# A change to a kernel

A Trainium2 kernel in raw Bass. Each change is traced through the code before it is run; then its result is given, and at the end why.

## The inputs

From the reference program:

~~~python
kernel_name = 'mk_gnn_resnorm_d1_gnn_r8_0db782'
_drawn_inputs = setup_inputs
def setup_inputs(seed: int=0):
    np.random.seed(seed)
    _w = jnp.asarray
    def _rec_inputs():
        import jax
        import jax.numpy as jnp
        _gk = jax.random.key(seed)
        x = -0.0001006 + 1 * jax.random.normal(jax.random.fold_in(_gk, 1), (6250, 96), jnp.float32)
        src = jax.random.randint(jax.random.fold_in(_gk, 2), (100000,), 0, 6250, jnp.int32)
        dst = jax.random.randint(jax.random.fold_in(_gk, 3), (100000,), 0, 6250, jnp.int32)
        _o = jnp.argsort(dst, stable=True)
        src = src[_o]
        dst = dst[_o]
        edge_attr_96 = 5.93493e-05 + 1.00006 * jax.random.normal(jax.random.fold_in(_gk, 11), (100000, 96), jnp.float32)
        return (x, src, dst, edge_attr_96)
    x, src, dst, edge_attr_96 = _rec_inputs()
    def _L0_gnn_setup():
        import jax, jax.numpy as jnp
        import numpy as np
        N_NODES = 6250
        N_EDGES = 100000
        IN_DIM = 96
        NUM_HEADS = 8
        HEAD_DIM = IN_DIM // NUM_HEADS
        key = jax.random.key(seed)
        ks = jax.random.split(key, 11)
        s = 1.0 / np.sqrt(IN_DIM)
        return {'x': jax.random.normal(ks[0], (N_NODES, IN_DIM), dtype=jnp.float32), 'edge_index': jax.random.randint(ks[1], (2, N_EDGES), 0, N_NODES, dtype=jnp.int64), 'edge_attr': jax.random.normal(ks[2], (N_EDGES, IN_DIM), dtype=jnp.float32), 'Wq': jax.random.normal(ks[3], (IN_DIM, IN_DIM), dtype=jnp.float32) * s, 'bq': jax.random.normal(ks[4], (IN_DIM,), dtype=jnp.float32) * s, 'Wk': jax.random.normal(ks[5], (IN_DIM, IN_DIM), dtype=jnp.float32) * s, 'bk': jax.random.normal(ks[6], (IN_DIM,), dtype=jnp.float32) * s, 'We': jax.random.normal(ks[7], (IN_DIM, IN_DIM), dtype=jnp.float32) * s, 'be': jax.random.normal(ks[8], (IN_DIM,), dtype=jnp.float32) * s, 'Wv': jax.random.normal(ks[9], (IN_DIM, IN_DIM), dtype=jnp.float32) * s, 'bv': jax.random.normal(ks[10], (IN_DIM,), dtype=jnp.float32) * s}
    _L0_gnn_all = _L0_gnn_setup()
    _L0_gnn_in = {k: v for k, v in _L0_gnn_all.items() if k in ('Wq', 'bq', 'Wk', 'bk', 'We', 'be', 'Wv', 'bv')}
    del _L0_gnn_all
    return {'x': x, 'src': src, 'dst': dst, 'edge_attr_96': edge_attr_96, 'L0_gnn_Wq': _L0_gnn_in['Wq'], 'L0_gnn_bq': _L0_gnn_in['bq'], 'L0_gnn_Wk': _L0_gnn_in['Wk'], 'L0_gnn_bk': _L0_gnn_in['bk'], 'L0_gnn_We': _L0_gnn_in['We'], 'L0_gnn_be': _L0_gnn_in['be'], 'L0_gnn_Wv': _L0_gnn_in['Wv'], 'L0_gnn_bv': _L0_gnn_in['bv']}
def setup_inputs(seed=0):
    import zlib
    import numpy as np
    out = dict(_drawn_inputs(seed))
    spreads = {}
    factors = {}
    for name, (base, spread) in spreads.items():
        noise = np.random.default_rng([zlib.crc32(name.encode()), seed]).standard_normal(out[name].shape)
        drawn = base * np.exp(spread * noise) if base else spread * noise
        out[name] = jnp.asarray(drawn.astype(out[name].dtype))
    for name, factor in factors.items():
        out[name] = (out[name] * factor).astype(out[name].dtype)
    return out
~~~

## The kernel

This version passes the check below. Parts that the changes do not touch are left out, as marked.

~~~python
import concourse.bass as bass
from concourse import mybir
from contextlib import ExitStack
P = 128
N = 6250
E = 100000
D = 96
H = 8
HD = D // H
DA = D + 1
T = 8
GE = T * P
NB = 96
TAIL_TILES = (8, 4, 2)
NG = NB + len(TAIL_TILES)
NW = -(-N // P)
NR = (NW + 1) * P
ML = D + H
EPS_Z = 1e-6
EPS_LN = 1e-5
U = 8
TURNS = NB // U
XG = 4
KV_CHUNKS = (4, 6, 10, 10, 8, 6, 4, 2)
Q_CHUNKS = (10, 10, 10, 10, 5, 5)
OT = NW
QB = 5
QW = 42
QR = 3 * QW
PW = QW
BG = 4
NBLK = NB // BG + 1
BC = 3
BW = BC * P
BT = 2 * BG
NX = NR + 4 * P
BLOCK_STEPS = 11
BLOCK_PLACES = {(0, 1): 0, (0, 2): 1, (0, 3): 2, (0, 4): 3, (0, 5): 4, (1, 0): 5, (1, 1): 6, (2, 0): 7, (2, 1): 8, (2, 2): 9,
                (2, 3): 10, (2, 4): 11}
PK, PT0 = 1, 4
PE_EDGES = (T - PT0) * P
OH, OH_FIRST = 14, 12
XP_CHUNKS = 5
OH_SHARE = 7
def chunked(sizes):
    return [(sum(sizes[:c]), size) for c, size in enumerate(sizes)]
def lap(r, k, ring):
    return (U // ring) * r + k // ring + 1
def gnn_program(nc, xT, ones, xrows, src, src_picked, dst_group, dst_tile, eaT, w_node, w_edge, out):
    f32, bf16, i32 = mybir.dt.float32, mybir.dt.bfloat16, mybir.dt.int32
    ALU, ACT, AX = mybir.AluOpType, mybir.ActivationFunctionType, mybir.AxisListType
    kv_table = nc.dram_tensor("kv_table", (NR, 2 * D), f32, kind="Internal").ap()
    q_table = nc.dram_tensor("q_table", (NR, 3 * D), bf16, kind="Internal").ap()
    rel_table = nc.dram_tensor("rel_table", (NG, GE), bf16, kind="Internal").ap()
    range_table = nc.dram_tensor("range_table", (2, NG, 2), f32, kind="Internal").ap()
    acc_table = nc.dram_tensor("acc_table", (NR, ML), f32, kind="Internal").ap()
    ctx = ExitStack()
    with ctx:
        def sb(name, shape, dt):
            return ctx.enter_context(nc.sbuf_tensor(name, shape, dt))
        def ps(name, shape, dt):
            return ctx.enter_context(nc.psum_tensor(name, shape, dt))
        sems = []
        def sem(name):
            sems.append(ctx.enter_context(nc.semaphore(name)))
            return sems[-1]
        wn = sb("wn", [DA, 3 * D], f32)
        we = sb("we", [DA, D], f32)
        xt = sb("xt", [P, NR], f32)
        kv = sb("kv", [P, U, T, 2 * D], f32)
        kv_stage = kv[:].rearrange("p s t f -> p (s t) f")[:, 0:NR // P]
        q_parts = sb("q_parts", [P, NR // P, 3, D], bf16)
        q_rest = sb("q_rest", [P, 2, QB, D], f32)
        blank = sb("blank", [P, BW], bf16)
        xg = sb("xg", [P, XG, T, D], f32)
# ... lines 76 to 93 left out
        node_id = sb("node_id", [P, 1], f32)
        node_row = sb("node_row", [P, P], f32)
        src_wide = sb("src_wide", [P, PE_EDGES], i32)
        src_short = sb("src_short", [P, PE_EDGES], mybir.dt.int16)
        node_of = sb("node_of", [P, NW], f32)
        onehot = xg[:].rearrange("p k t d -> p (k t d)").bitcast(bf16).rearrange("p (s e) -> p s e", e=PE_EDGES)
        x_nodes = xt[:, 0:NW * D].rearrange("p (t d) -> p t d", d=D)
        onehot_more = xt[:, NW * D:NW * D + (OH - OH_FIRST) * PE_EDGES // 2].bitcast(bf16).rearrange(
            "p (s e) -> p s e", e=PE_EDGES)
        x_edges = xt[0:DA, NR - PE_EDGES:NR]
        idx = sb("idx", [P, U, T], i32)
        ea = sb("ea", [DA, 2, GE], f32)
        rel = sb("rel", [P, 4, GE], bf16)
        qwin = sb("qwin", [P, 2, 2, D], bf16)
        pick = sb("pick", [P, 2, GE], bf16)
        place = sb("place", [P, 2, T, PW], f32)
# ... lines 110 to 125 left out
        psQ = ps("psQ", [P, 2, 512], f32)
        psA = ps("psA", [P, 512], f32)
        ps_pick = ps("ps_pick", [P, 512], f32)
        psI = ps("psI", [P, 512], f32)
        psW = ps("psW", [P, 512], f32)
        ps_ids = psI[:, 0:P]
        ps_wt = psW[:, 0:T * H]
        kv_banks = [psE[:, 0], psE[:, 1], psA[:], ps_pick[:]]
        turn_banks, conv_banks = [psE[:, 1], ps_pick[:], psQ[:, 0], psQ[:, 1]], [psA[:], psW[:, :]]
# ... lines 135 to 137 left out
        ids_made, ids_up, zero_set = sem("ids_made"), sem("ids_up"), sem("zero_set")
# ... lines 139 to 147 left out
        ea_in = [sem(f"ea_in{i}") for i in range(2)]
# ... lines 149 to 156 left out
        e_done, q_done, sum_done = sem("e_done"), sem("q_done"), sem("sum_done")
        pick_done, place_done = sem("pick_done"), sem("place_done")
        qk_done, qke_done, logit_done = sem("qk_done"), sem("qke_done"), sem("logit_done")
        clip_done, msg_done = sem("clip_done"), sem("msg_done")
        exp_done, wt_done = sem("exp_done"), sem("wt_done")
        last_root = sem("last_root")
        log_done, fin_done = sem("log_done"), sem("fin_done")
        x_in, x_hi, x_rest, x_mid, x_parts = sem("x_in"), sem("x_hi"), sem("x_rest"), sem("x_mid"), sem("x_parts")
        src_in, src_cast, oh_made, oh_used = sem("src_in"), sem("src_cast"), sem("oh_made"), sem("oh_used")
        picked_up, pconv_mm, pconv_up = sem("picked_up"), sem("pconv_mm"), sem("pconv_up")
        gathers_begun, stores_begun = sem("gathers_begun"), sem("stores_begun")
        def tiles(at):
            return TAIL_TILES[at - NB] if at >= NB else T
        def onehot_of(t):
            return onehot[:, t % OH] if t % OH < OH_FIRST else onehot_more[:, t % OH - OH_FIRST]
        def onehots(k):
            return range(OH_SHARE * (k - 1), OH_SHARE * k)
        def engine_turns(eng, body):
            for at in range(2 * U):
                body(at // U, at % U, at)
            with eng.Fori(2, TURNS - 1) as r:
                for k in range(U):
                    body(r, k, 2 * U + k)
            for at in range(NB - U, NG + 1):
                body(at // U, at % U, at)
        def edge_pass(first):
            def pooled(at):
                if not first or at < 2 * U or at % U != PK:
                    return tiles(at)
                return PT0 if at < NB else 0
            def load_rel(eng, r, k):
                eng.dma_start(rel[:, k % 4], rel_table[bass.ds(U * r + k, 1), :].broadcast_to([P, GE])
                              ).then_inc(rel_in[k % 4], 16)
            def load_idx(eng, g):
                eng.dma_start(idx[:, g % U], src[g]).then_inc(idx_in[g % U], 16)
            def load_ea(eng, r, k):
                eng.dma_start(ea[0:D, k % 2], eaT[bass.ds(U * r + k, 1)].rearrange("o d e -> (o d) e")
                              ).then_inc(ea_in[k % 2], 16)
            def load_windows(eng, r, k):
                _, bases = nc.values_load_multi_w_load_instructions(
                    qbase_int[0:1, bass.ds(2 * U * r + 2 * k, 2)], engines=[eng.engine], min_val=0, max_val=NR - QW)
                for h in range(2):
                    eng.dma_start(qwin[0:QR, k % 2, h],
                                  q_table[bass.ds(bases[h], QW), :].rearrange("p (s d) -> (p s) d", s=3)
                                  ).then_inc(qwin_in[k % 2], 16)
            with nc.Block() as block:
# ... lines 203 to 232 left out
                    def first_loads():
                        sp.wait_ge(rel_out, 16)
                        for g in range(3):
                            load_rel(sp, 0, g)
                        for g in range(2):
                            load_ea(sp, 0, g)
# ... lines 239 to 251 left out
                    def load_rows(q, half):
                        base = sp.value_load(block_int[0:1, bass.ds(q, 1)], min_val=0, max_val=NR - P)
                        sp.dma_start(xb[:, half].rearrange("p t d -> p (t d)"),
                                     xrows[bass.ds(base, BW), :].rearrange("(p t) d -> p (t d)", p=P)
                                     ).then_inc(xb_in[half], 16)
                    def store_rows(q, half, at):
                        base = sp.value_load(block_int[0:1, bass.ds(q, 1)], min_val=0, max_val=NR - P)
                        if at >= 2 * BG:
                            sp.wait_ge(ob_out, 16 * q)
                            sp.sem_inc(stores_begun, 1)
                        sp.wait_ge(fin_done, BC * q + BC)
                        sp.dma_start(out[bass.ds(base, BW), :].rearrange("(p t) d -> p (t d)", p=P),
                                     ob[:, half].rearrange("p t d -> p (t d)")).then_inc(ob_out, 16)
# ... lines 265 to 336 left out
                def _(pe):
# ... lines 338 to 366 left out
                    def to_edges_q(r, k, at):
                        g = U * r + k
                        pe.wait_ge(qwin_in[k % 2], 32 * lap(r, k, 2))
                        pe.wait_ge(pick_done, g + 1)
                        if at >= 1:
                            pe.wait_ge(qk_done, g)
                        for t in range(tiles(at)):
                            last = nc.tensor.matmul(
                                psQ[:, t % 2, t // 2 * D:(t // 2 + 1) * D],
                                pick[0:QR, k % 2, t * P:(t + 1) * P], qwin[0:QR, k % 2, t // (T // 2)],
                                start=True, stop=True)
                        last.then_inc(q_done, 1)
                    def to_edges_e(r, k, at):
                        g = U * r + k
                        pe.wait_ge(ea_in[k % 2], 16 * lap(r, k, 2))
                        if at >= 1:
                            pe.wait_ge(qke_done, g)
                        for t in range(tiles(at)):
                            last = nc.tensor.matmul(
                                psE[:, t % 2, t // 2 * D:(t // 2 + 1) * D],
                                ea[:, k % 2, t * P:(t + 1) * P], we[:], start=True, stop=True)
                        last.then_inc(e_done, 1)
                    def pick_nodes(r, k):
                        if k == 1:
                            pe.wait_ge(pconv_up, 2 * r - 1)
                        for t in onehots(k):
                            pe.wait_ge(oh_made, NW * r - NW + t + 1)
                            for s in range(3):
                                last = nc.tensor.matmul(ps_pick[0:D, 0:PE_EDGES], q_parts[:, t, s], onehot_of(t),
                                                        start=(t == 0 and s == 0), stop=(t == NW - 1 and s == 2))
                            last.then_inc(oh_used, 1)
                    def convert_picked(r, half):
                        if half == 0:
                            pe.wait_ge(picked_up, r - 1)
                        else:
                            pe.wait_ge(pconv_up, 2 * r - 2)
                        for j in range(2):
                            last = nc.tensor.matmul(ps_pick[:, j * 2 * D:(j + 1) * 2 * D],
                                                    x_edges[:, (2 * half + j) * P:(2 * half + j + 1) * P],
                                                    wn[:, 0:2 * D], start=True, stop=True)
                        last.then_inc(pconv_mm, 1)
                    def turn_block(q, half, chunks):
                        pe.wait_ge(block_up, q + 1)
                        nodes = accT[:, half, 0:chunks * P].rearrange("f (p t) -> f t p", t=chunks)
                        for t in range(chunks):
                            last = nc.tensor.transpose(psA[:, t * ML:(t + 1) * ML], nodes[:, t], identity[0:ML, 0:ML])
                        last.then_inc(block_turned, 1)
                    def block_offsets(q):
                        return nc.values_load_multi_w_load_instructions(
                            offsets_int[0:1, bass.ds((BT + 1) * q, BT + 1)], engines=[mybir.EngineType.PE],
                            min_val=0, max_val=BW - PW)[1]
                    at_offsets = []
                    def products(r, k, at):
# ... lines 420 to 422 left out
                        if first and BG <= at < NG and at % BG == 0:
                            turn_block(U // BG * r + k // BG - 1, 1 - k // BG, BC)
                        converts = first and k == 0 and 2 * U <= at <= NB
                        if converts:
                            convert_picked(r, 0)
                        if at + 1 < NG:
                            to_edges_q(r, k + 1, at + 1)
                        if converts:
                            convert_picked(r, 1)
                        if at + 1 < NG:
                            to_edges_e(r, k + 1, at + 1)
                        if first and k >= 1 and U <= at < NB:
                            pick_nodes(r, k)
                        if at < NG:
                            s = k % 2
                            pe.wait_ge(place_done, g + 1)
# ... lines 439 to 457 left out
                            last.then_inc(sum_done, 1)
                        if first and at == U - 1:
                            pe.wait_ge(x_parts, XP_CHUNKS)
                            pe.sem_inc(oh_used, 1)
                    if first:
                        pe.wait_ge(ids_up, 2)
                        for n in range(2 * XG):
                            pe.wait_ge(xg_in[n // 2], 16 * T)
# ... lines 466 to 471 left out
                        def convert(g):
                            turned_x = xt[0:DA, g * GE:(g + 1) * GE]
                            for b in range(T // 2):
                                n = T // 2 * g + b
                                if n >= 2:
                                    pe.wait_ge(conv_up, n - 1)
                                if b % 2 == 0:
                                    pe.wait_ge(turned_up, 2 * g + b // 2 + 1)
                                for j in range(2):
                                    last = nc.tensor.matmul(conv_banks[n % 2][:, j * 2 * D:(j + 1) * 2 * D],
                                                            turned_x[:, (2 * b + j) * P:(2 * b + j + 1) * P],
                                                            wn[:, 0:2 * D], start=True, stop=True)
                                last.then_inc(conv_mm, 1)
                        for g in range(XG - 1):
                            convert(g)
                        pe.wait_ge(turned_up, 2 * XG)
                    to_edges_e(0, 0, 0)
                    to_edges_q(0, 0, 0)
                    if first:
                        convert(XG - 1)
# ... lines 492 to 500 left out
                def _(act):
# ... lines 502 to 517 left out
                        def leading(n):
                            act.wait_ge(q_mm, n + 1)
                            nc.scalar.activation(
                                q_parts[:, n * QB:(n + 1) * QB, 0],
                                q_banks[n % 4][:, 0:QB * D].rearrange("p (j f) -> p j f", j=QB), ACT.Copy,
                                scale=float(HD) ** -0.5).then_inc(q_hi, 1)
# ... lines 524 to 545 left out
                    def x_chunk(tensor, c):
                        each = -(-NW // XP_CHUNKS)
                        return tensor[:, c * each:min(c * each + each, NW)]
                    def leading_x(c):
                        if c == 0:
                            act.wait_ge(q_out, 16 * len(Q_CHUNKS))
                            act.wait_ge(x_in, 16)
                        nc.scalar.activation(x_chunk(q_parts, c)[:, :, 0], x_chunk(x_nodes, c), ACT.Copy
                                             ).then_inc(x_hi, 1)
                    def middle_x(c):
                        act.wait_ge(x_rest, c + 1)
                        nc.scalar.activation(x_chunk(q_parts, c)[:, :, 1], x_chunk(x_nodes, c), ACT.Copy
                                             ).then_inc(x_mid, 1)
                    def keep_picked(r, half, at):
                        act.wait_ge(pconv_mm, 2 * r - 3 + half)
                        t0 = (PT0 if at < NB else 0) + 2 * half
                        nc.scalar.activation(
                            kv[:, PK, t0:t0 + 2],
                            ps_pick[:, 0:4 * D].rearrange("p (j f) -> p j f", j=2), ACT.Copy).then_inc(pconv_up, 1)
                    def block_rstd(q, count):
                        act.wait_ge(block_steps, BLOCK_STEPS * q + 7)
                        nc.scalar.activation(spread[:, 1, 0:count], spread[:, 0, 0:count], ACT.Ln).then_inc(log_done, 1)
                        act.wait_ge(log_done, q + 1)
                        nc.scalar.activation(spread[:, 2, 0:count], spread[:, 1, 0:count], ACT.Exp, scale=-0.5
                                             ).then_inc(block_root, 1)
                    def weights(r, k, at):
# ... lines 572 to 574 left out
                        if first and 3 <= at < 3 + XP_CHUNKS:
                            middle_x(at - 3)
                        converts = first and k == 0 and 2 * U <= at <= NB
                        if converts:
                            act.wait_ge(oh_used, NW * r - NW + 1)
                            nc.scalar.activation(x_edges[0:D], ps_pick[0:D, 0:PE_EDGES], ACT.Copy).then_inc(picked_up, 1)
                        if first and BG <= at < NG and at % BG == 0:
                            act.wait_ge(sum_done, g)
                            nc.scalar.activation(accT[:, 1 - k // BG], psA[0:ML, 0:BW], ACT.Copy).then_inc(block_up, 1)
                        if converts:
                            keep_picked(r, 0, at)
                            keep_picked(r, 1, at)
                        if at < NG:
                            act.wait_ge(clip_done, g + 1)
                            if at >= 1:
# ... lines 590 to 597 left out
                                                 ACT.Exp).then_inc(wt_done, 1)
                        if first and BG <= at < NG and at % BG == 1:
                            block_rstd(U // BG * r + k // BG - 1, BC)
                        if at + 3 < NG:
                            load_rel(act, r, k + 3)
                        if at + 2 < NG:
                            load_ea(act, r, k + 2)
                            load_windows(act, r, k + 2)
                        if at + U < NG and not (first and at < XG):
                            act.dma_start(idx[:, k], src[bass.ds(g + U, 1)].rearrange("o p t -> (o p) t")
                                          ).then_inc(idx_in[k], 16)
                    act.sem_inc(pconv_up, 1)
                    engine_turns(act, weights)
                    if first:
                        act.wait_ge(sum_done, NG)
                        nc.scalar.activation(accT[:, 0, 0:P], psA[0:ML, 0:P], ACT.Copy).then_inc(block_up, 1)
                        block_rstd(NBLK - 1, 1)
                    else:
# ... lines 616 to 620 left out
                def _(dve):
                    chained = [0]
                    def link(ins):
                        chained[0] += 1
                        ins.then_inc(tables_chain, 1)
                        dve.wait_ge(tables_chain, chained[0])
                    if first:
                        dve.wait_ge(ids_made, 3)
                        nc.vector.tensor_copy(ps_ids, node_row[:]).then_inc(ids_up, 1)
                        nc.vector.tensor_scalar(identity[:], node_row[:], node_id[:], None, ALU.is_equal
                                                ).then_inc(ids_up, 1)
                        nc.vector.memset(blank[:], 0.0).then_inc(zero_set, 1)
                        dve.wait_ge(dst_in, 32)
                        halves = dstg[:].rearrange("g (h e) -> g h e", h=2)
# ... lines 635 to 721 left out
                    def make_pick(r, k, at):
                        g = U * r + k
                        dve.wait_ge(rel_in[k % 4], 16 * lap(r, k, 4))
                        if at >= 2:
                            dve.wait_ge(q_done, g - 1)
                        nc.vector.tensor_scalar(pick[0:QR, k % 2], rel[0:QR, k % 4], query_id[0:QR], None,
                                                ALU.is_equal).then_inc(pick_done, 1)
                    def make_place(r, k, at):
                        g = U * r + k
                        nt = tiles(at)
                        if at >= 2:
                            dve.wait_ge(sum_done, g - 1)
                        nc.vector.tensor_tensor(
                            place[:, k % 2, 0:nt], ps_ids[:, 0:PW].unsqueeze(1).broadcast_to([P, nt, PW]),
                            rel_tile[:, bass.ds(g * T, nt)].unsqueeze(2).broadcast_to([P, nt, PW]),
                            ALU.is_equal).then_inc(place_done, 1)
                    def x_chunk(tensor, c):
                        each = -(-NW // XP_CHUNKS)
                        return tensor[:, c * each:min(c * each + each, NW)]
                    def rest_x(c):
                        dve.wait_ge(x_hi, c + 1)
                        nc.vector.tensor_tensor(x_chunk(x_nodes, c), x_chunk(x_nodes, c), x_chunk(q_parts, c)[:, :, 0],
                                                ALU.subtract).then_inc(x_rest, 1)
                    def last_x(c):
                        dve.wait_ge(x_mid, c + 1)
                        nc.vector.tensor_tensor(x_chunk(q_parts, c)[:, :, 2], x_chunk(x_nodes, c),
                                                x_chunk(q_parts, c)[:, :, 1], ALU.subtract).then_inc(x_parts, 1)
                    def make_onehots(r, k):
                        if k == 1:
                            dve.wait_ge(oh_used, NW * r - NW + 1)
                            dve.wait_ge(src_in, 16 * r)
                            nc.vector.tensor_copy(src_short[:], src_wide[:]).then_inc(src_cast, 1)
                            dve.wait_ge(src_cast, r)
                        for t in onehots(k):
                            if t >= OH:
                                dve.wait_ge(oh_used, NW * r - NW + t - OH + 2)
                            nc.vector.tensor_scalar(onehot_of(t), src_short[:], node_of[:, t:t + 1], None,
                                                    ALU.is_equal).then_inc(oh_made, 1)
                    def block_step(n, q, half, count, rows_in, lap_of_rows):
                        if n == 0:
                            dve.wait_ge(block_turned, q + 1)
                        elif n < BLOCK_STEPS:
                            dve.wait_ge(block_steps, BLOCK_STEPS * q + n)
                        sums = psA[:, 0:count * ML].rearrange("p (t f) -> p t f", t=count)
                        y, held, rz = yb[:, 0:count], slice(0, count), rzb[:, :, 0:count]
                        if n == 0:
                            last = nc.vector.tensor_scalar(rz[:, 0], sums[:, :, D:ML], EPS_Z, None, ALU.add)
                        if n == 1:
                            last = nc.vector.reciprocal(rz[:, 1], rz[:, 0])
                        if n == 2:
                            last = nc.vector.tensor_tensor(
                                y.rearrange("p t (h d) -> p t h d", h=H),
                                sums[:, :, 0:D].rearrange("p t (h d) -> p t h d", h=H),
                                rz[:, 1].unsqueeze(3).broadcast_to([P, count, H, HD]), ALU.mult)
                        if n == 3:
                            dve.wait_ge(rows_in, 16 * lap_of_rows)
                            last = nc.vector.tensor_tensor(y, y, xb[:, half] if count == BC else xlast[:], ALU.add)
                        if n == 4:
                            for t in range(count):
                                last = nc.vector.bn_stats(bn[:, t], yb[:, t])
                        if n == 5:
                            dve.sem_inc(stats_seen, 1)
                            for t in range(count):
                                last = nc.vector.bn_aggr(stat[:, t], bn[:, t])
                        if n == 6:
                            last = nc.vector.tensor_scalar(spread[:, 0, held], stat[:, held, 1], EPS_LN, None, ALU.add)
                        if n == 7:
                            dve.wait_ge(block_root, q + 1)
                            last = nc.vector.tensor_tensor(spread[:, 3, held], spread[:, 2, held], spread[:, 2, held],
                                                           ALU.mult)
                        if n == 8:
                            last = nc.vector.tensor_tensor(spread[:, 3, held], spread[:, 3, held], spread[:, 0, held],
                                                           ALU.mult)
                        if n == 9:
                            last = nc.vector.tensor_scalar(spread[:, 4, held], spread[:, 3, held], -0.5, 1.5,
                                                           ALU.mult, ALU.add)
                        if n == 10:
                            last = nc.vector.tensor_tensor(spread[:, 5, held], spread[:, 2, held], spread[:, 4, held],
                                                           ALU.mult)
                        if n < BLOCK_STEPS:
                            last.then_inc(block_steps, 1)
                        else:
                            dve.wait_ge(block_steps, BLOCK_STEPS * q + BLOCK_STEPS)
                            for t in range(count):
                                nc.vector.tensor_scalar(ob[:, half, t], yb[:, t], stat[:, t, 0:1], spread[:, 5, t:t + 1],
                                                        ALU.subtract, ALU.mult).then_inc(fin_done, 1)
                    def arithmetic(r, k, at):
# ... lines 809 to 812 left out
                        nt = tiles(at)
                        def between(place):
                            step = BLOCK_PLACES.get((at % BG, place))
                            if not first or at < BG or step is None:
                                return
                            if step == BLOCK_STEPS and at >= 3 * BG:
                                dve.wait_ge(ob_out, 16 * (U // BG) * r + 16 * (k // BG) - 32)
                            block_step(step, U // BG * r + k // BG - 1, 1 - k // BG, BC, xb_in[1 - k // BG], r + k // BG)
                        if first and U <= at < NB and k >= 1:
                            make_onehots(r, k)
                        dve.wait_ge(q_done, g + 1)
                        if at >= 1:
                            dve.wait_ge(qke_done, g)
                        if first and at < XG:
                            dve.wait_ge(conv_up, T // 2 * (k + 1))
                        else:
                            fills = r if first and k < XG else r + 1
                            if first and k == PK and at >= 2 * U:
                                if at < NB:
                                    dve.wait_ge(kv_in[k], 16 * (PT0 * r + T - PT0))
                                dve.wait_ge(pconv_up, 2 * r - 1)
                            else:
                                dve.wait_ge(kv_in[k], 16 * (T * fills - (T - nt)))
                        by_bank = dict(b=2, t=nt // 2)
                        nc.vector.tensor_tensor(
# ... lines 838 to 889 left out
        def next_pass():
            nc.all_engine_barrier(sems_to_clear=range(sems[0].num, sems[-1].num + 1))
# ... lines 892 to 902 left out
                def _(sp):
                    sp.dma_start(hsum, acc_table[0:NW * P, :].rearrange("(p t) f -> p t f", p=P)).then_inc(w_in, 16)
                    sp.dma_start(xr, xrows[0:NW * P, :].rearrange("(p t) f -> p t f", p=P)).then_inc(we_in, 16)
                    sp.wait_ge(fin_done, 1)
                    sp.dma_start(out[0:NW * P, :].rearrange("(p t) f -> p t f", p=P), y).then_inc(kv_out, 16)
                    sp.wait_ge(kv_out, 16)
                @block.scalar
                def _(act):
                    act.wait_ge(log_done, 1)
                    nc.scalar.activation(y2, y, ACT.Square).then_inc(last_root, 1)
                    act.wait_ge(log_done, 2)
                    nc.scalar.activation(st[:, 3], st[:, 2], ACT.Sqrt).then_inc(last_root, 1)
# ... lines 915 to 917 left out
                    def link(ins):
                        chained[0] += 1
                        ins.then_inc(tables_chain, 1)
                        dve.wait_ge(tables_chain, chained[0])
# ... lines 922 to 950 left out
def kernel(x, src, dst, edge_attr_96, L0_gnn_Wq, L0_gnn_bq, L0_gnn_Wk, L0_gnn_bk, L0_gnn_We, L0_gnn_be,
# ... lines 952 to 989 left out
    args = [nc.dram_tensor(n, a.shape, mybir.dt.from_np(a.dtype), kind="ExternalInput").ap()
            for n, a in arrays.items()]
    out = nc.dram_tensor("out", (NX, D), mybir.dt.float32, kind="ExternalOutput").ap()
# ... lines 993 to 996 left out
~~~

## The check

Each version is built for the chip and then run in the instruction-level simulator with its race detector on. The run must end, and the outputs must be finite and agree with the reference within bounds. A version can fail by a data race, a semaphore race, a deadlock, NaN or inf, wrong values, a read of memory that it has not written, or a refusal by the build. The simulator fills memory that was never written with NaN and refuses most reads of bytes that still belong to an earlier tile. The race detector takes semaphore waits and drains, with what follows from them, as order. Queue order serves between TensorE's matmuls and transposes, except in the row-tile case below; on another engine it does not order a compute instruction's write after an earlier compute instruction's read, whatever the distance. It also counts as data races, when nothing orders them, two engines on one PSUM bank and 32-partition quadrant, reads included; two matmuls from different row tiles of one tiling mode into one bank and quadrant; and two Pool instructions in which different Q7 cores both read or both write the same 16 partitions, the cores being counted from each operand's start partition. A wait on an engine's compute instruction covers its earlier compute instructions. Most reads of SBUF or PSUM bytes last written under another tensor's name are refused, padding included.

## Change 1, to the kernel above

~~~diff
--- before.py
+++ after.py
@@ -37,11 +37,13 @@
 BLOCK_STEPS = 11
 BLOCK_PLACES = {(0, 1): 0, (0, 2): 1, (0, 3): 2, (0, 4): 3, (0, 5): 4, (1, 0): 5, (1, 1): 6, (2, 0): 7, (2, 1): 8, (2, 2): 9,
                 (2, 3): 10, (2, 4): 11}
-PK, PT0 = 1, 4
-PE_EDGES = (T - PT0) * P
-OH, OH_FIRST = 14, 12
+PK, PT0 = 1, 3
+PT = T - PT0
+PE_EDGES = PT * P
+PICK_CHUNKS = (12, 13, 12, 12)
+SEGS = len(PICK_CHUNKS) * PT
+OH_FIRST, OH_NEXT = 9, 12
 XP_CHUNKS = 5
-OH_SHARE = 7
 def chunked(sizes):
     return [(sum(sizes[:c]), size) for c, size in enumerate(sizes)]
 def lap(r, k, ring):
@@ -96,10 +98,14 @@
         src_wide = sb("src_wide", [P, PE_EDGES], i32)
         src_short = sb("src_short", [P, PE_EDGES], mybir.dt.int16)
         node_of = sb("node_of", [P, NW], f32)
-        onehot = xg[:].rearrange("p k t d -> p (k t d)").bitcast(bf16).rearrange("p (s e) -> p s e", e=PE_EDGES)
+        onehot = xg[:].rearrange("p k t d -> p (k t d)")[:, 0:OH_FIRST * PE_EDGES // 2].bitcast(bf16).rearrange(
+            "p (s e) -> p s e", e=PE_EDGES)
         x_nodes = xt[:, 0:NW * D].rearrange("p (t d) -> p t d", d=D)
-        onehot_more = xt[:, NW * D:NW * D + (OH - OH_FIRST) * PE_EDGES // 2].bitcast(bf16).rearrange(
+        onehot_next = xt[:, NW * D:NW * D + (OH_NEXT - OH_FIRST) * PE_EDGES // 2].bitcast(bf16).rearrange(
             "p (s e) -> p s e", e=PE_EDGES)
+        onehot_last = xt[:, 0:max(PICK_CHUNKS) * PE_EDGES // 2].bitcast(bf16).rearrange("p (s e) -> p s e", e=PE_EDGES)
+        parts = sb("parts", [P, len(PICK_CHUNKS), PT, 3, D], bf16)
+        identity_short = sb("identity_short", [P, P], bf16)
         x_edges = xt[0:DA, NR - PE_EDGES:NR]
         idx = sb("idx", [P, U, T], i32)
         ea = sb("ea", [DA, 2, GE], f32)
@@ -126,9 +132,8 @@
         psQ = ps("psQ", [P, 2, 512], f32)
         psA = ps("psA", [P, 512], f32)
         ps_pick = ps("ps_pick", [P, 512], f32)
-        psI = ps("psI", [P, 512], f32)
+        ps_turn = ps("ps_turn", [P, 512], f32)
         psW = ps("psW", [P, 512], f32)
-        ps_ids = psI[:, 0:P]
         ps_wt = psW[:, 0:T * H]
         kv_banks = [psE[:, 0], psE[:, 1], psA[:], ps_pick[:]]
         turn_banks, conv_banks = [psE[:, 1], ps_pick[:], psQ[:, 0], psQ[:, 1]], [psA[:], psW[:, :]]
@@ -162,15 +167,21 @@
         last_root = sem("last_root")
         log_done, fin_done = sem("log_done"), sem("fin_done")
         x_in, x_hi, x_rest, x_mid, x_parts = sem("x_in"), sem("x_hi"), sem("x_rest"), sem("x_mid"), sem("x_parts")
-        src_in, src_cast, oh_made, oh_used = sem("src_in"), sem("src_cast"), sem("oh_made"), sem("oh_used")
+        src_in, src_cast, oh_made = sem("src_in"), sem("src_cast"), sem("oh_made")
+        picked, parts_up, picks_turned = sem("picked"), sem("parts_up"), sem("picks_turned")
         picked_up, pconv_mm, pconv_up = sem("picked_up"), sem("pconv_mm"), sem("pconv_up")
         gathers_begun, stores_begun = sem("gathers_begun"), sem("stores_begun")
         def tiles(at):
             return TAIL_TILES[at - NB] if at >= NB else T
-        def onehot_of(t):
-            return onehot[:, t % OH] if t % OH < OH_FIRST else onehot_more[:, t % OH - OH_FIRST]
-        def onehots(k):
-            return range(OH_SHARE * (k - 1), OH_SHARE * k)
+        def chunk_tiles(c):
+            return range(sum(PICK_CHUNKS[:c]), sum(PICK_CHUNKS[:c + 1]))
+        def onehot_of(c, n):
+            if c % 2:
+                return onehot_last[:, n]
+            return onehot[:, n] if n < OH_FIRST else onehot_next[:, n - OH_FIRST]
+        def segments(k):
+            at = 5 * (k // 2) + 3 * (k % 2)
+            return [(s // PT, s % PT) for s in range(at, at + 3 - k % 2)]
         def engine_turns(eng, body):
             for at in range(2 * U):
                 body(at // U, at % U, at)
@@ -376,33 +387,54 @@
                                 pick[0:QR, k % 2, t * P:(t + 1) * P], qwin[0:QR, k % 2, t // (T // 2)],
                                 start=True, stop=True)
                         last.then_inc(q_done, 1)
-                    def to_edges_e(r, k, at):
+                    def to_edges_e(r, k, at, half):
                         g = U * r + k
-                        pe.wait_ge(ea_in[k % 2], 16 * lap(r, k, 2))
-                        if at >= 1:
-                            pe.wait_ge(qke_done, g)
-                        for t in range(tiles(at)):
+                        nt = tiles(at)
+                        if half == 0:
+                            pe.wait_ge(ea_in[k % 2], 16 * lap(r, k, 2))
+                            if at >= 1:
+                                pe.wait_ge(qke_done, g)
+                        for t in range(nt // 2 * half, nt // 2 * (half + 1)):
                             last = nc.tensor.matmul(
                                 psE[:, t % 2, t // 2 * D:(t // 2 + 1) * D],
                                 ea[:, k % 2, t * P:(t + 1) * P], we[:], start=True, stop=True)
-                        last.then_inc(e_done, 1)
-                    def pick_nodes(r, k):
-                        if k == 1:
-                            pe.wait_ge(pconv_up, 2 * r - 1)
-                        for t in onehots(k):
-                            pe.wait_ge(oh_made, NW * r - NW + t + 1)
-                            for s in range(3):
-                                last = nc.tensor.matmul(ps_pick[0:D, 0:PE_EDGES], q_parts[:, t, s], onehot_of(t),
-                                                        start=(t == 0 and s == 0), stop=(t == NW - 1 and s == 2))
-                            last.then_inc(oh_used, 1)
-                    def convert_picked(r, half):
-                        if half == 0:
-                            pe.wait_ge(picked_up, r - 1)
+                        if half == 1:
+                            last.then_inc(e_done, 1)
+                    def pick_segment(r, c, j, at):
+                        if c > 0 or j > 0:
+                            pe.wait_ge(parts_up, SEGS * r - SEGS + PT * c + j)
+                        elif at >= 2 * U:
+                            pe.wait_ge(pconv_up, 3 * r - 4)
+                        for n, t in enumerate(chunk_tiles(c)):
+                            if j == 0:
+                                pe.wait_ge(oh_made, NW * r - NW + t + 1)
+                            last = nc.tensor.matmul(ps_pick[:, 0:3 * D], onehot_of(c, n)[:, j * P:(j + 1) * P],
+                                                    q_parts[:, t].rearrange("p s d -> p (s d)"),
+                                                    start=(n == 0), stop=(n == PICK_CHUNKS[c] - 1))
+                        last.then_inc(picked, 1)
+                    def turn_picks(r, at):
+                        if at >= 2 * U:
+                            pe.wait_ge(pconv_up, 3 * r - 3)
+                        for j in range(PT):
+                            if j == 0:
+                                pe.wait_ge(parts_up, SEGS * r - 1)
+                            if j == PT - 1:
+                                pe.wait_ge(parts_up, SEGS * r)
+                            bank, at_col = (ps_turn, j * P) if j < 4 else (ps_pick, 0)
+                            for n in range(3 * len(PICK_CHUNKS)):
+                                last = nc.tensor.matmul(bank[0:D, at_col:at_col + P], parts[:, n // 3, j, n % 3],
+                                                        identity_short[:], start=(n == 0),
+                                                        stop=(n == 3 * len(PICK_CHUNKS) - 1))
+                            if j == 3 or j == PT - 1:
+                                last.then_inc(picks_turned, 1)
+                    def convert_picked(r, part):
+                        if part < 2:
+                            pe.wait_ge(picked_up, 2 * r - 3 + part)
                         else:
-                            pe.wait_ge(pconv_up, 2 * r - 2)
-                        for j in range(2):
-                            last = nc.tensor.matmul(ps_pick[:, j * 2 * D:(j + 1) * 2 * D],
-                                                    x_edges[:, (2 * half + j) * P:(2 * half + j + 1) * P],
+                            pe.wait_ge(pconv_up, 3 * r - 5)
+                        bank = ps_pick if part == 1 else ps_turn
+                        for n, j in enumerate(range(2 * part, min(2 * part + 2, PT))):
+                            last = nc.tensor.matmul(bank[:, n * 2 * D:(n + 1) * 2 * D], x_edges[:, j * P:(j + 1) * P],
                                                     wn[:, 0:2 * D], start=True, stop=True)
                         last.then_inc(pconv_mm, 1)
                     def turn_block(q, half, chunks):
@@ -423,16 +455,26 @@
                         if first and BG <= at < NG and at % BG == 0:
                             turn_block(U // BG * r + k // BG - 1, 1 - k // BG, BC)
                         converts = first and k == 0 and 2 * U <= at <= NB
+                        picks = first and U <= at < NB
                         if converts:
                             convert_picked(r, 0)
+                            convert_picked(r, 1)
                         if at + 1 < NG:
                             to_edges_q(r, k + 1, at + 1)
-                        if converts:
-                            convert_picked(r, 1)
+                        if picks:
+                            pick_segment(r, *segments(k)[0], at)
                         if at + 1 < NG:
-                            to_edges_e(r, k + 1, at + 1)
-                        if first and k >= 1 and U <= at < NB:
-                            pick_nodes(r, k)
+                            to_edges_e(r, k + 1, at + 1, 0)
+                        if picks:
+                            pick_segment(r, *segments(k)[1], at)
+                        if converts and at < NB:
+                            convert_picked(r, 2)
+                        if at + 1 < NG:
+                            to_edges_e(r, k + 1, at + 1, 1)
+                        if picks and k % 2 == 0:
+                            pick_segment(r, *segments(k)[2], at)
+                        if picks and k == U - 1:
+                            turn_picks(r, at)
                         if at < NG:
                             s = k % 2
                             pe.wait_ge(place_done, g + 1)
@@ -458,7 +500,6 @@
                             last.then_inc(sum_done, 1)
                         if first and at == U - 1:
                             pe.wait_ge(x_parts, XP_CHUNKS)
-                            pe.sem_inc(oh_used, 1)
                     if first:
                         pe.wait_ge(ids_up, 2)
                         for n in range(2 * XG):
@@ -485,7 +526,8 @@
                         for g in range(XG - 1):
                             convert(g)
                         pe.wait_ge(turned_up, 2 * XG)
-                    to_edges_e(0, 0, 0)
+                    to_edges_e(0, 0, 0, 0)
+                    to_edges_e(0, 0, 0, 1)
                     to_edges_q(0, 0, 0)
                     if first:
                         convert(XG - 1)
@@ -556,12 +598,25 @@
                         act.wait_ge(x_rest, c + 1)
                         nc.scalar.activation(x_chunk(q_parts, c)[:, :, 1], x_chunk(x_nodes, c), ACT.Copy
                                              ).then_inc(x_mid, 1)
-                    def keep_picked(r, half, at):
-                        act.wait_ge(pconv_mm, 2 * r - 3 + half)
-                        t0 = (PT0 if at < NB else 0) + 2 * half
+                    def keep_parts(r, c, j):
+                        act.wait_ge(picked, SEGS * r - SEGS + PT * c + j + 1)
+                        nc.scalar.activation(parts[:, c, j], ps_pick[:, 0:3 * D].rearrange("p (s d) -> p s d", s=3),
+                                             ACT.Copy).then_inc(parts_up, 1)
+                    def keep_turned(r):
+                        act.wait_ge(picks_turned, 2 * r - 1)
+                        nc.scalar.activation(x_edges[0:D, 0:4 * P], ps_turn[0:D, :], ACT.Copy).then_inc(picked_up, 1)
+                        act.wait_ge(picks_turned, 2 * r)
+                        nc.scalar.activation(x_edges[0:D, 4 * P:PT * P], ps_pick[0:D, 0:P], ACT.Copy
+                                             ).then_inc(picked_up, 1)
+                    def keep_picked(r, part, at):
+                        act.wait_ge(pconv_mm, 3 * r - 5 + part)
+                        t0 = (PT0 if at < NB else 0) + 2 * part
+                        count = min(2, PT - 2 * part)
+                        bank = ps_pick if part == 1 else ps_turn
                         nc.scalar.activation(
-                            kv[:, PK, t0:t0 + 2],
-                            ps_pick[:, 0:4 * D].rearrange("p (j f) -> p j f", j=2), ACT.Copy).then_inc(pconv_up, 1)
+                            kv[:, PK, t0:t0 + count],
+                            bank[:, 0:count * 2 * D].rearrange("p (j f) -> p j f", j=count), ACT.Copy
+                            ).then_inc(pconv_up, 1)
                     def block_rstd(q, count):
                         act.wait_ge(block_steps, BLOCK_STEPS * q + 7)
                         nc.scalar.activation(spread[:, 1, 0:count], spread[:, 0, 0:count], ACT.Ln).then_inc(log_done, 1)
@@ -575,9 +630,7 @@
                         if first and 3 <= at < 3 + XP_CHUNKS:
                             middle_x(at - 3)
                         converts = first and k == 0 and 2 * U <= at <= NB
-                        if converts:
-                            act.wait_ge(oh_used, NW * r - NW + 1)
-                            nc.scalar.activation(x_edges[0:D], ps_pick[0:D, 0:PE_EDGES], ACT.Copy).then_inc(picked_up, 1)
+                        picks = first and U <= at < NB
                         if first and BG <= at < NG and at % BG == 0:
                             act.wait_ge(sum_done, g)
                             nc.scalar.activation(accT[:, 1 - k // BG], psA[0:ML, 0:BW], ACT.Copy).then_inc(block_up, 1)
@@ -598,15 +651,25 @@
                                                  ACT.Exp).then_inc(wt_done, 1)
                         if first and BG <= at < NG and at % BG == 1:
                             block_rstd(U // BG * r + k // BG - 1, BC)
+                        if picks:
+                            keep_parts(r, *segments(k)[0])
                         if at + 3 < NG:
                             load_rel(act, r, k + 3)
                         if at + 2 < NG:
                             load_ea(act, r, k + 2)
+                        if picks:
+                            keep_parts(r, *segments(k)[1])
+                        if converts and at < NB:
+                            keep_picked(r, 2, at)
+                        if at + 2 < NG:
                             load_windows(act, r, k + 2)
                         if at + U < NG and not (first and at < XG):
                             act.dma_start(idx[:, k], src[bass.ds(g + U, 1)].rearrange("o p t -> (o p) t")
                                           ).then_inc(idx_in[k], 16)
-                    act.sem_inc(pconv_up, 1)
+                        if picks and k % 2 == 0:
+                            keep_parts(r, *segments(k)[2])
+                        if picks and k == U - 1:
+                            keep_turned(r)
                     engine_turns(act, weights)
                     if first:
                         act.wait_ge(sum_done, NG)
@@ -626,8 +689,9 @@
                         dve.wait_ge(tables_chain, chained[0])
                     if first:
                         dve.wait_ge(ids_made, 3)
-                        nc.vector.tensor_copy(ps_ids, node_row[:]).then_inc(ids_up, 1)
                         nc.vector.tensor_scalar(identity[:], node_row[:], node_id[:], None, ALU.is_equal
+                                                ).then_inc(ids_up, 1)
+                        nc.vector.tensor_scalar(identity_short[:], node_row[:], node_id[:], None, ALU.is_equal
                                                 ).then_inc(ids_up, 1)
                         nc.vector.memset(blank[:], 0.0).then_inc(zero_set, 1)
                         dve.wait_ge(dst_in, 32)
@@ -732,7 +796,7 @@
                         if at >= 2:
                             dve.wait_ge(sum_done, g - 1)
                         nc.vector.tensor_tensor(
-                            place[:, k % 2, 0:nt], ps_ids[:, 0:PW].unsqueeze(1).broadcast_to([P, nt, PW]),
+                            place[:, k % 2, 0:nt], node_row[:, 0:PW].unsqueeze(1).broadcast_to([P, nt, PW]),
                             rel_tile[:, bass.ds(g * T, nt)].unsqueeze(2).broadcast_to([P, nt, PW]),
                             ALU.is_equal).then_inc(place_done, 1)
                     def x_chunk(tensor, c):
@@ -746,17 +810,20 @@
                         dve.wait_ge(x_mid, c + 1)
                         nc.vector.tensor_tensor(x_chunk(q_parts, c)[:, :, 2], x_chunk(x_nodes, c),
                                                 x_chunk(q_parts, c)[:, :, 1], ALU.subtract).then_inc(x_parts, 1)
-                    def make_onehots(r, k):
-                        if k == 1:
-                            dve.wait_ge(oh_used, NW * r - NW + 1)
-                            dve.wait_ge(src_in, 16 * r)
+                    def make_onehots(r, k, at):
+                        c = (k // 2 + 1) % len(PICK_CHUNKS)
+                        tiles_now = chunk_tiles(c)[0:6] if k % 2 == 0 else chunk_tiles(c)[6:]
+                        if k == U - 2:
+                            dve.wait_ge(src_in, 16 * r + 16)
                             nc.vector.tensor_copy(src_short[:], src_wide[:]).then_inc(src_cast, 1)
-                            dve.wait_ge(src_cast, r)
-                        for t in onehots(k):
-                            if t >= OH:
-                                dve.wait_ge(oh_used, NW * r - NW + t - OH + 2)
-                            nc.vector.tensor_scalar(onehot_of(t), src_short[:], node_of[:, t:t + 1], None,
-                                                    ALU.is_equal).then_inc(oh_made, 1)
+                            dve.wait_ge(src_cast, r + 1)
+                        if k < U - 2 and k % 2 == 0 and (c > 1 or at >= 2 * U):
+                            dve.wait_ge(picked, SEGS * r - SEGS + PT * (c - 1) if c > 1 else SEGS * r - SEGS)
+                        if k == U - 2 and at >= U:
+                            dve.wait_ge(picked, SEGS * r - SEGS + 3 * PT)
+                        for t in tiles_now:
+                            nc.vector.tensor_scalar(onehot_of(c, t - chunk_tiles(c)[0]), src_short[:], node_of[:, t:t + 1],
+                                                    None, ALU.is_equal).then_inc(oh_made, 1)
                     def block_step(n, q, half, count, rows_in, lap_of_rows):
                         if n == 0:
                             dve.wait_ge(block_turned, q + 1)
@@ -818,8 +885,8 @@
                             if step == BLOCK_STEPS and at >= 3 * BG:
                                 dve.wait_ge(ob_out, 16 * (U // BG) * r + 16 * (k // BG) - 32)
                             block_step(step, U // BG * r + k // BG - 1, 1 - k // BG, BC, xb_in[1 - k // BG], r + k // BG)
-                        if first and U <= at < NB and k >= 1:
-                            make_onehots(r, k)
+                        if first and (U <= at < NB and k < U - 2 or at < NB - U and k >= U - 2):
+                            make_onehots(r, k, at)
                         dve.wait_ge(q_done, g + 1)
                         if at >= 1:
                             dve.wait_ge(qke_done, g)
@@ -830,7 +897,7 @@
                             if first and k == PK and at >= 2 * U:
                                 if at < NB:
                                     dve.wait_ge(kv_in[k], 16 * (PT0 * r + T - PT0))
-                                dve.wait_ge(pconv_up, 2 * r - 1)
+                                dve.wait_ge(pconv_up, 3 * r - 3 if at < NB else 3 * r - 4)
                             else:
                                 dve.wait_ge(kv_in[k], 16 * (T * fills - (T - nt)))
                         by_bank = dict(b=2, t=nt // 2)
~~~

### Trace

1. Hunks in order.
   - Constants: PT0 4→3, PT=5, PE_EDGES 512→640, chunks (12,13,12,12)=49=NW, SEGS=20.
   - SBUF: `onehot` is cut to 9 slots of xg, `onehot_next` is 3 slots of xt, `onehot_last` is 13 slots on xt from column 0. `parts` and `identity_short` are new.
   - PSUM: psI becomes `ps_turn`, and `ps_ids` goes.
   - Semaphores: `oh_used` goes; `picked`, `parts_up`, `picks_turned` come.
   - PE: the edge projection is halved; `pick_segment`, `turn_picks` and a three-part `convert_picked` are added. The increment of `oh_used` goes.
   - ACT: `keep_parts`, `keep_turned`, three-part `keep_picked`; the opening `pconv_up` increment goes.
   - DVE: `identity_short` is made, place reads `node_row`, one-hots run two steps ahead, new pconv counts.

2. Regions. xg holds 4·8·96=3072 words; 9·320=2880 fits. xt has NR=6400 columns: x_nodes 0..4704, onehot_next 4704..5664, x_edges 5760..6400, so these are disjoint. onehot_last is 0..4160 and does lie over x_nodes. PSUM keeps the same number of tensors. New SBUF is 4·5·3·96·2=11520 bytes of parts, 256 of identity, 512 and 256 for the source rows, about 12.3 KiB. The printed tensors come to roughly 150 KB before it; the total cannot be formed, because declarations are left out.

3. Operands. The pick matmul takes onehot [128,128] bf16 against q_parts[:,t] as 288 bf16 columns: 288 fp32 fit one bank. The turn is parts [128,96] against identity [128,128], giving [96,128], with each j a closed group. A later start clears written bits of the bank but not data, as the Trainium skill's PSUM page says, so j=0..3 coexist in ps_turn. `identity_short` is written by the second ids_up increment, and PE waits `ids_up, 2`. `node_row` was completed before the DVE's `ids_made, 3`; both inputs of the place comparison start at partition 0.

4. Values. A one-hot product picks one bf16 part or 0 exactly, so the bf16 `parts` are lossless. The turn adds 12 terms per edge: nine zero and the three parts of x. No precision question remains.

5. Segments. segments(0)=0,1,2; (1)=3,4; (2)=5,6,7; (6)=15,16,17; (7)=18,19. Chunk c occupies k=2c and 2c+1. The wait before a segment is parts_up 20(r-1)+5c+j, exactly all earlier segments, so ps_pick has been read. For c=j=0 at r=2 it is pconv_up 2, which is part 1, the ps_pick user. At r=1 there is no wait. Is an older reader of ps_pick outstanding? It is in turn_banks, and PE passed `turned_up, 2 * XG` before the loop. Closed.

6. One-hot production. Turn 0, k=6 and 7 make c=0 (oh_made 1..12); turn 1, k=0,1 make c=1 (13..25), k=2,3 c=2, k=4,5 c=3 (to 49), k=6,7 the next c=0. PE needs 49(r-1)+t+1, matching. The last producer is at=87, and turn 11 makes c=1..3 from at=88 to 93. Casts number 11 as before.

7. Reuse of slots. c=2 overwrites c=0 after picked 20(r-1)+5; c=3 overwrites c=1 after +10; next c=0 after +15; c=1 of r≥2 after 20(r-1). Each equals the last read of that buffer. At (r,2) PE's fifth segment sits in products(k=1), which needs ACT weights(k=1), which needs DVE clip of k=1: all earlier than DVE k=2. No cycle.

8. The first onehot_last, at=8, has no picked wait. Can it overwrite x_nodes still being read? n=0..5 cover columns 0..1920, x chunks 0 and 1; n=6..12 come at at=9. ACT's reads are covered, since `last_x` waits x_mid. DVE's own reads in `last_x` need more than queue order. Where `last_x` is called is left out. ACT waits `clip_done` and gives `wt_done` each step, and PE returns `sum_done`, for which `make_place` waits; a DVE wait on either covers DVE work before the clip or message. Chunks 0 and 1 are due several steps earlier than 8, chunks 3 and 4 are touched only at 9. No failure is shown here, but the exact call is unseen.

9. The c=0 write at at=6: xg was read by the opening transposes. DVE at at=3 waited `conv_up, 16`, whose matmuls follow every transpose on PE. onehot_next columns were read by table matmuls, also earlier on PE. Closed.

10. src_short at (r,6) is overwritten before the picked wait of that branch. The last readers are the c=3 one-hots at (r,4) and (r,5). Between them DVE goes through a full arithmetic step, whose results travel to ACT and PE; a wait on something later than those reads orders them. The old explicit wait is gone, so this rests on such a wait. The source load is left out; it now is needed at 8r-2. If it is keyed to src_cast, the counts are reached earlier than before, not later.

11. Turning. j=0..3 need segments through 18: parts_up 20r-1. j=4 needs 20r, which also frees ps_pick. For r≥2, ps_turn's prior reader is part 2, pconv_up 3r-3. `keep_turned` raises picked_up to 2r-1 then 2r. PE at products(7) waits on ACT weights(7), whose keeps come after wt; DVE arithmetic(7) used e and q from products(6), so nothing circles. Rewriting `parts` in the next turn follows ACT waits on later PE picks.

12. Conversion at r=2, k=0: part 0 waits picked_up 1, writes ps_turn; part 1 waits 2, writes ps_pick; part 2 waits pconv_up 1, writes ps_turn. ACT's pconv_mm waits are 1, 2, 3. DVE at at=17 wants pconv_up 3 = 3r-3. At r=12 only parts 0 and 1 run: 30+2=32, and DVE at at=97 wants 3·12-4=32; its 4 tiles are parts 0 and 1.
    kv_in: slot 1 gets 0 at r=0, 8 at r=1, then 3 each, so 3r+5, equal to PT0·r+T-PT0.

13. Halved to_edges_e: 2 tail tiles give one per half; e_done comes only from half 1, later on the same PE queue, so it covers half 0. ACT's earlier load_ea still follows clip_done of that step. The ones row of x_edges now starts at 5760 and is not overwritten by any one-hot; its load is left out, as is the host layout of the tail's 640 picked sources.

14. Weighing: every count traced agrees and no printed line gives a failure. The riskiest access is onehot_last over x_nodes with the DVE's own reads, together with src_short; a DVE wait on something later than those reads likely closes them. What remains is unseen space, source loads and host layout. The forecast is a pass.

Verdict before the run: it passes the check (chance of passing: 77 in 100).

### Result

The version passed the check. It also gave the right result on a Trainium2 chip.

## Why change 1 passed

A near version deadlocked:

~~~text
DeadlockException: Deadlock detected!
simulate(): machine quiescent with 13 timeline(s) still parked — deadlock:
  Core 0: PE waits for ACT, ACT waits for PE.
  The program has branches, so an instruction said to be still to come may never run.
  Core 0: PE is stuck at I-3148 (Matmult, kernel.py:444): block_up (Sem162) is 3 and must be >= 4. ACT I-6070 (Activation, kernel.py:639) would add 1, but comes 4 instructions after I-6062, where ACT is stuck; 6 more instructions would add to it.
[cut]
~~~

From that version to this one:

~~~diff
--- before.py
+++ after.py
@@ -632,10 +632,10 @@
                         converts = first and k == 0 and 2 * U <= at <= NB
                         picks = first and U <= at < NB
+                        if first and BG <= at < NG and at % BG == 0:
+                            act.wait_ge(sum_done, g)
+                            nc.scalar.activation(accT[:, 1 - k // BG], psA[0:ML, 0:BW], ACT.Copy).then_inc(block_up, 1)
                         if converts:
                             keep_picked(r, 0, at)
                             keep_picked(r, 1, at)
-                        if first and BG <= at < NG and at % BG == 0:
-                            act.wait_ge(sum_done, g)
-                            nc.scalar.activation(accT[:, 1 - k // BG], psA[0:ML, 0:BW], ACT.Copy).then_inc(block_up, 1)
                         if at < NG:
                             act.wait_ge(clip_done, g + 1)
~~~

The fragile place is the start of a turn, where PE and ACT exchange two results in a fixed order. In `products` at k=0, PE first runs `turn_block`, which waits `block_up, q + 1`, and only then `convert_picked(r, 0)` and `convert_picked(r, 1)`, which raise `pconv_mm`. In `weights`, this version has ACT wait `sum_done, g`, copy psA with `.then_inc(block_up, 1)`, and only afterwards call `keep_picked`, which waits `pconv_mm`. Both queues therefore take the block first and the conversion second.

The near version calls `keep_picked(r, 0, at)` before that copy. The first turn with conversions is r=2, at=16, where the block is q = 2·2+0-1 = 3. PE then needs `block_up` 4, and the message shows 3. ACT's adding instruction I-6070 stands 4 behind I-6062, where ACT is stuck; I-6062 is likely the first `keep_picked`, since the message does not name its wait. PE cannot raise `pconv_mm` until ACT copies, and ACT cannot copy until PE converts.

The rule comes from the code and the message: on two in-order queues, a wait must not stand ahead of the increment that the other queue needs before it can meet that wait. The unchanged kernel already has the copy ahead of `keep_picked`.

The trace in hindsight. The forecast was right. Step 12 came nearest: it recounted the `pconv_mm` and `pconv_up` values, all correct, but did not set `keep_picked` against the `block_up` copy and `turn_block`, the order on which the near version failed. Step 14's "riskiest access", onehot_last and src_short, is another place.

Step 6 is false in "The last producer is at=87": one-hots are still made up to at=93, as the same sentence of the trace goes on to say; 87 is the last for chunk 0 only.

Steps 8, 10 and 13 rested on left-out calls, source loads and host layout. The pass settles the doubts about space, those loads and the tail's layout for this run; it also shows that no race was reported on onehot_last or src_short. The chip run gave the right result.

To carry over. When a change rewrites a two-engine exchange inside a loop step that already holds another exchange between the same engines, list both queues' waits and increments in issue order and check that they take the exchanges in a compatible order, besides checking the counts.
